# A change to a kernel

A Trainium2 kernel in raw Bass. Each change is traced through the code before it is run; then its result is given, and at the end why.

## The inputs

From the reference program:

~~~python
kernel_name = 'mk_adaln_d2_jaxref_r8_f45a03'
~~~

The reference program's inputs, by name, type and shape:

~~~text
L0_attn_data: float32 [1, 2048, 512]
L0_attn_mask: int32 [512, 512]
L0_attn_weight: float32 [512, 512]
L0_attn_bias: float32 [512]
L0_ffn_gate_w: float32 [1376, 512]
L0_ffn_up_w: float32 [1376, 512]
L0_ffn_down_w: float32 [512, 1376]
L0_ffn_gate_a: float32 [16, 512]
L0_ffn_gate_b: float32 [1376, 16]
L0_ffn_up_a: float32 [16, 512]
L0_ffn_up_b: float32 [1376, 16]
L0_ffn_down_a: float32 [16, 1376]
L0_ffn_down_b: float32 [512, 16]
L0_c: float32 [1, 512]
L0_wmod: float32 [512, 3072]
L1_attn_W_in: float32 [2048, 512]
L1_attn_conv_w: float32 [1024, 4]
L1_attn_conv_b: float32 [1024]
L1_attn_W_x: float32 [64, 1024]
L1_attn_W_dt: float32 [1024, 32]
L1_attn_b_dt: float32 [1024]
L1_attn_A_log: float32 [1024, 16]
L1_attn_D: float32 [1024]
L1_attn_W_out: float32 [512, 1024]
L1_ffn_base_W: float32 [512, 512]
L1_ffn_router_W: float32 [8, 512]
L1_ffn_lora_A: float32 [8, 512, 16]
L1_ffn_lora_B: float32 [8, 16, 512]
L1_c: float32 [1, 512]
L1_wmod: float32 [512, 3072]
~~~

## The kernel

This version passes the check below. Parts that the changes do not touch are left out, as marked.

~~~python
from contextlib import ExitStack
from concourse import mybir
F32 = mybir.dt.float32
F16 = mybir.dt.float16
I32 = mybir.dt.int32
U32 = mybir.dt.uint32
ALU = mybir.AluOpType
ACT = mybir.ActivationFunctionType
X = mybir.AxisListType.X
P = 128
T = 2048
D = 512
KD = D // P
HID = 1376
KH = -(-HID // P)
LORA = 16
NB = D // 32
CH = 256
TT = CH // P
NCH = T // CH
DI = 1024
KI = DI // P
NS = 16
RDT = 32
TAPS = 4
NE = 8
ER = NE * LORA
RA = NE + ER
WS = 64.0
DG = 4
NDG = KI // DG
AHEAD = 4
STEPS = NDG * NS
LN_EPS = 1e-5
RMS_EPS = 1e-6
DTB_AT = {0: (4, 5), 1: (6, 7)}
# ... lines 37 to 54 stand in the diff
    return k * per + (j + 1)
def build(nc, A, out):
    with ExitStack() as ctx:
        def sb(name, shape, dt=F32, c=ctx):
            return c.enter_context(nc.sbuf_tensor(name, shape, dt))
        def ps(name, shape, c):
            return c.enter_context(nc.psum_tensor(name, shape, F32))
# ... lines 62 to 68 stand in the diff
        wo_l = sb("wo_l", [P, KI, D], F16)
# ... lines 70 to 73 left out
        wx_h = sb("wx_h", [P, KI, RDT + 2 * NS], F16)
        wx_l = sb("wx_l", [P, KI, RDT + 2 * NS], F16)
        ra_h = sb("ra_h", [P, KD, RA], F16)
        ra_l = sb("ra_l", [P, KD, RA], F16)
# ... lines 78 to 94 stand in the diff
            w0_l = sb("w0_l", [P, KD, D], F16, layer0)
            g_h = sb("g_h", [P, KD, HID], F16, layer0)
            g_l = sb("g_l", [P, KD, HID], F16, layer0)
            u_h = sb("u_h", [P, KD, HID], F16, layer0)
# ... lines 99 to 114 left out
def setup(nc, A, W, c, sb, ps, sems):
    SLOTS = 3
# ... lines 117 to 128 left out
    sgn = sb("sgn", [P, D], F32, c)
# ... lines 130 to 132 left out
    ps_lora = ps("ps_lora", [P, 2048], c)
    ps_mod = ps("ps_mod", [P, 2, D], c)
    ps_mask = ps("ps_mask", [P, D], c)
    ps_row = ps("ps_row", [P, D], c)
    S = sems("cvec_loaded silu_c_done silu_cb_done wmod_0 wmod_1 wmod_used mod_step mod_done "
             "stage_0 stage_1 stage_2 stage_pre stage_hi stage_lo lora_loaded lora_zero lora_hi lora_split lora_mm blk_loaded bias_mm "
             "mask_sums mask_mm bias_loaded row_step", c)
# ... lines 140 to 142 left out
    def piece(kind, no, src, rows, high, low, parts, ln=None):
# ... lines 144 to 170 left out
    N = len(pieces)
    kinds = [x[0] for x in pieces]
    before = {3: ((0, 0),), 4: ((0, 1),), 5: ((0, 3),), 6: ((0, 4),), 7: ((0, 2),), 8: ((0, 5),), 9: ((1, 0),), 11: ((1, 1),),
              13: ((1, 2),), 15: ((1, 3),), 16: ((1, 4),), 17: ((1, 5),)}
    mods = [m for n in range(N) for m in before.get(n, ())]
# ... lines 176 to 200 left out
        for n, (kind, _, cols, rows, src, _) in enumerate(pieces):
# ... lines 202 to 290 left out
    def _(act):
# ... lines 292 to 300 left out
        for n in range(1, N):
            kind, _, _, rows, _, cuts = pieces[n]
# ... lines 303 to 311 left out
            for a, b, high, low, col in cuts:
                src = stage[0:rows, n % SLOTS, a:b]
# ... lines 314 to 319 left out
    def _(dve):
# ... lines 321 to 325 left out
        for l in range(2):
            last = nc.vector.tensor_copy(silu_cb[:, l], silu_c[:, l, :].unsqueeze(2).to_broadcast([P, KD, P]))
        last.then_inc(S["silu_cb_done"], 1)
        step = [0]
        def stepped(op):
            op.then_inc(S["mod_step"], 1)
            step[0] += 1
            dve.wait_ge(S["mod_step"], step[0])
        def diagonal(dst, src, tiles):
            stepped(nc.vector.tensor_tensor(picked[:, 0:tiles], src.rearrange("p (m q) -> p m q", q=P),
                                            W["ident"][:].unsqueeze(1).to_broadcast([P, tiles, P]), ALU.mult))
            return nc.vector.tensor_reduce(dst, picked[:, 0:tiles], X, ALU.add)
        def adaln(m):
# ... lines 339 to 342 left out
            src = ps_mod[:, i % 2]
            if q in (2, 5):
                dst = W["mod0"][:, q // 3, :] if l == 0 else gate1[:, q // 3, :]
# ... lines 346 to 349 left out
                nc.vector.scalar_tensor_tensor(dst, sgn[:], 1.0, dst, ALU.subtract, ALU.mult).then_inc(S["mod_done"], 1)
                return
            ln = q // 3
            dst = (W["shift0"], W["scale0"], shift, scale)[2 * l + q % 3][:, ln]
            if q % 3 == 0:
                op = diagonal(dst, src, KD)
                if l:
                    stepped(op)
                    op = nc.vector.tensor_copy(shift_b[:, ln], dst.unsqueeze(2).to_broadcast([P, KD, P]))
            else:
                stepped(diagonal(dst, src, KD))
# ... lines 361 to 366 stand in the diff
                dve.wait_ge(S["bias_mm"], bias_no[n])
# ... lines 368 to 383 stand in the diff
                low = lora_s[at:at + LORA, r % 2, j, 0:w]
                nc.vector.scalar_tensor_tensor(low, lora_f[at:at + LORA, j * lora_widths[r][0]:j * lora_widths[r][0] + w], WS, low, ALU.mult, ALU.subtract)\
                  .then_inc(S["lora_split"], 1)
        def low_part(n):
            _, _, _, rows, _, cuts = pieces[n]
# ... lines 389 to 394 left out
        for n in range(N):
# ... lines 396 to 406 left out
            kind, no, cols, rows, _, cuts = pieces[n]
            dve.wait_ge(stage_in[n % SLOTS], 16 * (n // SLOTS + 1))
            st = stage[0:rows, n % SLOTS, 0:cols]
# ... lines 410 to 439 left out
def products(pe, out, left, right, first=True, last=True):
    n = len(left)
    for k, ((lh, ll), (rh, rl)) in enumerate(zip(left, right)):
        pe.matmul(out, lh, rh, start=(first and k == 0), stop=False)
        pe.matmul(out, lh, rl, start=False, stop=False)
        mm = pe.matmul(out, ll, rh, start=False, stop=(last and k == n - 1))
    return mm
def layer_0(nc, A, x2_dram, W, c, sb, ps, sems):
# ... lines 448 to 458 left out
    RING = 3
# ... lines 460 to 468 left out
    ps_o = ps("ps_o", [P, TT, D], c)
    S = sems("x_loaded xb_done stats_done aggr_done veps_done rstd_done norm_done hT_done t_mm t_hi t_lo "
             "lin_mm o_used x1_done x1r_done gu_mm sil_done hid_done hid_hi hid_lo down_mm x2_done x2_stored met_dve met_pool", c)
# ... lines 472 to 474 left out
    ga, gb = W["mod0"][:, 0, :], W["mod0"][:, 1, :]
# ... lines 476 to 600 left out
            nc.gpsimd.tensor_tensor(veps[:], mv[:, :, 1], W["epsilon"][:], ALU.add).then_inc(S["veps_done"], 1)
# ... lines 602 to 630 left out
    def _(dve):
# ... lines 632 to 651 left out
        def hidden(k, m):
            rows = hid_rows(m)
# ... lines 654 to 704 left out
        for m in range(KH):
            hidden(NCH - 1, m)
        for t in range(TT):
            add_swiglu(NCH - 1, t, True)
def layer_1(nc, A, x2_dram, bt_dram, out, W, c, sb, ps, sems):
    xa = sb("xn", [P, TT, D], F32, c)
# ... lines 711 to 725 stand in the diff
    xw = sb("xw", [P, 2, TAPS - 1 + CH], F32, c)
    th = sb("th", [P, 2, CH], F32, c)
# ... lines 728 to 733 stand in the diff
    ssn = sb("ssn", [P, TT, RDT + 2 * NS], F32, c)
    c_cur = sb("c_cur", [P, TT, NS], F32, c)
# ... lines 736 to 753 stand in the diff
    mv = sb("mv1", [P, TT, 2], F32, c)
    veps = sb("veps1", [P, TT], F32, c)
    rstd = sb("rstd1", [P, TT], F32, c)
    rl = sb("rl", [P, TT, RA], F32, c)
    top = sb("top", [P, TT, 8], F32, c)
    top_at = sb("top_at", [P, TT, 8], U32, c)
    at = sb("at", [P, TT, 2], F32, c)
# ... lines 761 to 765 left out
    mid = y32[:, 0].rearrange("p (t w) -> p t w", w=ER)
    mid_h = sb("mid_h", [P, TT, P], F16, c)
    mid_l = sb("mid_l", [P, TT, P], F16, c)
    ps_a = ps("ps_a", [P, DG, CH], c)
    ps_h = ps("ps_h", [P, TT, D], c)
# ... lines 771 to 783 stand in the diff
    b_in = (S["b_0"], S["b_1"], S["b_2"], S["b_3"])
    BQ = NS // 4
# ... lines 786 to 796 stand in the diff
        return ps_m[:, m % 3, 0:CH] if m % 3 < 2 else ps_s[:, 0:CH]
    def turned_at(i, use, t):
        return (i * USES + use) * TT + (t + 1)
# ... lines 800 to 817 stand in the diff
                    sp.wait_ge(S["dbu_done"], (n - 1) * STEPS + (NS + BQ * q + BQ))
# ... lines 819 to 824 stand in the diff
                    sp.wait_ge(S["t3_mm"], n * TT)
# ... lines 826 to 850 left out
    def at_slot(table, s, lag=1):
        return table.get(s - lag, ())
    @block.tensor
    def _(pe):
# ... lines 855 to 859 left out
        def turn_in(n, t, dst, t_mm, norm):
            pe.wait_ge(norm, n * TT + (t + 1))
            for k in range(KD):
                tr = pe.transpose(dst[:, k * P:(k + 1) * P], xa[:, t, k * P:(k + 1) * P], W["ident"][:])
# ... lines 864 to 885 left out
        def gate_tile(n, m):
# ... lines 887 to 892 left out
            elif m < 6:
                pe.wait_ge(S["dt_abs"], value(n, KI, m + 2))
            else:
                pe.wait_ge(S["gate_sg"], n * KI + (m - 1))
# ... lines 897 to 904 stand in the diff
            elif m in (4, 5):
# ... lines 906 to 908 left out
            if m == 0:
                pe.wait_ge(S["tsb_done"], n + 1)
            pe.matmul(ps_m[:, m % 2, 0:CH], w_dt[:, m * P:(m + 1) * P], tsb[0:RDT, :], start=True, stop=True)\
                .then_inc(S["dt_mm"], 1)
        def wx(n):
            pe.wait_ge(S["u_done"], n * KI + (KI - 1))
            pe.wait_ge(S["u_lo"], n * KI + KI)
            for t in range(TT):
                tok = slice(t * P, (t + 1) * P)
                mm = products(pe, ps_m[:, 0, t * 64:(t + 1) * 64], [(u_h[:, k, tok], u_l[:, k, tok]) for k in range(KI)],
                              [(W["wx_h"][:, k], W["wx_l"][:, k]) for k in range(KI)])
            mm.then_inc(S["wx_mm"], 1)
        def turn_tsb(n):
            take_s(S["tsb_done"], n + 1)
# ... lines 923 to 952 stand in the diff
            if m % DG == 0:
                pe.wait_ge(S["hT_used"], turned_at(i, use_of_step(NS - 1 if m == 0 else STEPS - 1), TT - 1))
            for t in range(TT):
                tr = pe.transpose(ps_s[:, t * P:(t + 1) * P], acc[:, t, m * P:(m + 1) * P], W["ident"][:])
            tr.then_inc(S["y_mm"], 1)
        def out_projection(p, q, first):
            t, part = q // 4, q % 4
            if t == 0:
                pe.wait_ge(S["y_lo"], p * KI + 2 * (part + 1))
# ... lines 962 to 968 left out
            mm = products(pe, ps_o[:], [(y_h[:, k, tok], y_l[:, k, tok]) for k in ks],
                          [(W["wo_h"][:, k], W["wo_l"][:, k]) for k in ks], part == 0, part == 3)
            if part == 3:
                mm.then_inc(S["wo_mm"], 1)
        def router(p):
            for t in range(TT):
# ... lines 975 to 982 stand in the diff
            pe.wait_ge(S["mid_done"], p + 1)
            for t in range(TT):
                tr = pe.transpose(ps_s[:, t * P:(t + 1) * P], mid[:, t, :], W["ident"][:])
            tr.then_inc(S["mid_mm"], 1)
        def experts(p, q):
# ... lines 988 to 991 left out
            if part == 0:
# ... lines 993 to 996 left out
                products(pe, ps_o[:], left[:2], right[:2], True, False)
# ... lines 998 to 1012 stand in the diff
# ... lines 1013 to 1048 left out
                if p is not None and s == MID_AT:
                    turn_mid(p)
# ... lines 1051 to 1058 stand in the diff
        for m in range(KI):
# ... lines 1060 to 1087 left out
        pe.wait_ge(S["t4_lo"], NCH * TT)
# ... lines 1089 to 1093 left out
    def _(act):
        def exps(i, s, first):
            g, st = s // NS, s % NS
            if st == 0:
                act.wait_ge(S["dt_done"], i * 2 + (g + 1))
# ... lines 1099 to 1111 stand in the diff
              .then_inc(hi, 1)
        def x_in(n, m, first):
            act.wait_ge(S["x_mm"], value(n, KI, m))
            if not (first and m < 2):
                act.wait_ge(S["conv_pe"], n * KI + (m - 1))
            nc.scalar.activation(xw[:, m % 2, 0:TAPS - 1], hist[:, m], ACT.Copy).then_inc(S["xw_done"], 1)
# ... lines 1118 to 1123 left out
        def x_tanh(n, m, first):
# ... lines 1125 to 1129 left out
            nc.scalar.activation(th[:, m % 2], x_bank(m), ACT.Tanh).then_inc(S["tanh_done"], 1)
        def u_high(n, m):
            act.wait_ge(S["u_done"], value(n, KI, m))
            nc.scalar.activation(u_h[:, m], u[:, m], ACT.Copy).then_inc(S["u_hi"], 1)
        def gate_tanh(i, m, first=False):
            act.wait_ge(S["gate_mm"], value(i, KI, m))
# ... lines 1136 to 1139 left out
            nc.scalar.activation(th[:, m % 2], ps_m[:, m % 2, 0:CH], ACT.Tanh, scale=0.5 / WS).then_inc(S["gate_th"], 1)
# ... lines 1141 to 1149 stand in the diff
            act.wait_ge(S["dt_abs"], n * KI + (g + 1) * DG)
            nc.scalar.activation(ab[:], ab[:], ACT.Exp, scale=-1.0).then_inc(S["dt_exp"], 1)
            act.wait_ge(S["dt_exp"], n * 2 + (g + 1))
            nc.scalar.activation(ab[:], ab[:], ACT.Ln, bias=1.0).then_inc(S["dt_ln"], 1)
# ... lines 1154 to 1161 left out
        def ssm_in(n):
            act.wait_ge(S["wx_mm"], n + 1)
            nc.scalar.activation(ssm[:].rearrange("p t w -> p (t w)"), ps_m[:, 0, 0:TT * 64], ACT.Copy, scale=1.0 / WS)\
# ... lines 1165 to 1174 stand in the diff
              .then_inc(S["rl_done"], 1)
        def router_exp(p):
            act.wait_ge(S["gap_done"], p + 1)
            nc.scalar.activation(e2[:], gap[:], ACT.Exp).then_inc(S["e2_done"], 1)
        def mid_high(p):
            act.wait_ge(S["mid_mm"], p + 1)
            nc.scalar.activation(mid_h[:].rearrange("p t w -> p (t w)"), ps_s[:, 0:TT * P], ACT.Copy).then_inc(S["mid_hi"], 1)
        def keep_c(i, first):
            if not first:
                act.wait_ge(S["hT_used"], i * (USES * TT))
            act.wait_ge(S["ssn_done"], i * 2 + 2)
            nc.scalar.activation(c_cur[:], ssn[:, :, RDT + NS:], ACT.Copy).then_inc(S["c_done"], 1)
        def others(i, p, n, first, s):
# ... lines 1188 to 1222 left out
            if n is not None:
                for m in at_slot(GA_AT, s):
                    gate_tanh(n, m)
                for m in at_slot(DTA_AT, s):
# ... lines 1227 to 1233 stand in the diff
        def iteration(i, p, n, first):
# ... lines 1235 to 1248 stand in the diff
            high(0, t, S["t3_mm"], S["t3_hi"], h3_h, ps_s)
# ... lines 1250 to 1279 left out
    def _(pool):
        def db(i, s, first):
            g, st = s // NS, s % NS
            if st % BQ == 0 and g == 0:
                pool.wait_ge(b_in[st // BQ], i * 16 + 16)
            if st == 0:
                pool.wait_ge(S["dtu_done"], i * 2 + (g + 1))
            if not (first and s < AHEAD):
# ... lines 1288 to 1293 stand in the diff
            pool.wait_ge(ve, n + 1)
            nc.gpsimd.tensor_tensor(rstd[:], veps[:], W["mhalf"][:, 0:TT], ALU.pow).then_inc(rs, 1)
        def u_low(n, m):
            pool.wait_ge(S["u_hi"], value(n, KI, m))
# ... lines 1298 to 1304 stand in the diff
                                    W["mhalf"][:, 0:TT * 3], ALU.pow).then_inc(S["rms_done"], 1)
        def dt_add(n, g):
            pool.wait_ge(S["dt_ln"], n * 2 + (g + 1))
# ... lines 1308 to 1315 stand in the diff
            nc.gpsimd.tensor_scalar(e2p[:], e2[:], 1.0, None, ALU.add).then_inc(S["e2p_done"], 1)
# ... lines 1317 to 1321 left out
            pool.wait_ge(S["at_done"], p + 1)
            pool.sem_inc(S["met_pool"], 1)
# ... lines 1324 to 1337 left out
        def others(i, p, n, first, s):
# ... lines 1339 to 1347 left out
            if n is not None:
                for m in at_slot(XT_AT, s, 7):
# ... lines 1350 to 1362 stand in the diff
            if n is not None and s == 30:
                dt_u(n, 0)
# ... lines 1365 to 1370 stand in the diff
        inv_std(0, S["aggr_a"], S["veps_a"], S["rstd_a"])
# ... lines 1372 to 1386 left out
    @block.vector
# ... lines 1388 to 1399 stand in the diff
            g, st, use = s // NS, s % NS, use_of_step(s)
            for t in range(TT):
                dve.wait_ge(S["hT_done"], turned_at(i, use, t))
                dve.wait_ge(S["hT_used"], i * (USES * TT) + (use * TT + t - 1))
                part = acc[:, t, g * DG * P:(g + 1) * DG * P]
# ... lines 1405 to 1411 stand in the diff
                dve.wait_ge(S["hT_done"], turned_at(i, use, t))
                nc.vector.tensor_copy(acc[:, t, g * DG * P:(g + 1) * DG * P], ps_h[:, t]).then_inc(S["hT_used"], 1)
        def statistics(n, src, st, ag):
            for t in range(TT):
                nc.vector.bn_stats(stats[:, t], src[:, t]).then_inc(st, 1)
            for t in range(TT):
                dve.wait_ge(st, n * TT + (t + 1))
                dve.sem_inc(S["met_dve"], 1)
# ... lines 1420 to 1433 left out
        def make_sg(i, m, first=False):
# ... lines 1435 to 1438 left out
        def mean_squares(n):
# ... lines 1440 to 1442 left out
            nc.vector.tensor_reduce(msq[:, :, 0:1], ssn[:, :, 0:RDT].unsqueeze(2), X, ALU.add).then_inc(S["ms_done"], 1)
# ... lines 1444 to 1446 left out
            nc.vector.tensor_scalar(mse[:, :, 0:1], msq[:, :, 0:1], 1.0 / RDT, RMS_EPS, ALU.mult, ALU.add).then_inc(S["me_done"], 1)
            nc.vector.tensor_scalar(mse[:, :, 1:3], msq[:, :, 1:3], 1.0 / NS, RMS_EPS, ALU.mult, ALU.add).then_inc(S["me_done"], 1)
        def rms_apply(n):
            dve.wait_ge(S["rms_done"], n + 1)
            nc.vector.tensor_tensor(ssn[:, :, 0:RDT], ssm[:, :, 0:RDT], rms[:, :, 0:1].to_broadcast([P, TT, RDT]), ALU.mult)\
              .then_inc(S["ssn_done"], 1)
            nc.vector.tensor_tensor(ssn[:, :, RDT:].rearrange("p t (b s) -> p t b s", b=2),
                                    ssm[:, :, RDT:].rearrange("p t (b s) -> p t b s", b=2),
# ... lines 1455 to 1463 stand in the diff
            dve.wait_ge(S["x3_loaded"], p * 16 + 16)
            nc.vector.scalar_tensor_tensor(x3[:, t], ps_o[:], 1.0 / WS, x3[:, t], ALU.mult, ALU.add).then_inc(S["x3_done"], 1)
        def choose(p):
            dve.wait_ge(S["rl_done"], p + 1)
            dve.sem_inc(S["met_dve"], 1)
            for t in range(TT):
                nc.vector.max(top[:, t], rl[:, t, 0:NE]).then_inc(S["top_done"], 1)
            for t in range(TT):
# ... lines 1472 to 1479 stand in the diff
                                    mid_h[:].rearrange("p t w -> p (t w)"), ALU.subtract).then_inc(S["mid_lo"], 1)
        def add_experts(p, t):
            dve.wait_ge(S["base_mm"], value(p, TT, t))
            nc.vector.scalar_tensor_tensor(x3[:, t], ps_o[:], 1.0 / WS, x3[:, t], ALU.mult, ALU.add).then_inc(S["out_done"], 1)
# ... lines 1484 to 1502 stand in the diff
                        make_y(p, m, False)
                if n is not None and s == 2:
                    normalise(n, xa, S["rstd_a"], S["norm_a"])
                for m in at_slot(GB_AT, s, 2):
                    make_sg(i, m, first)
                if n is not None:
                    for t in at_slot(T3_AT, s):
                        low(n, t, S["t3_hi"], S["t3_lo"], h3_h, h3_l, ps_s)
                if p is not None and s == 7:
# ... lines 1512 to 1521 stand in the diff
                if n is not None:
# ... lines 1523 to 1529 stand in the diff
                if n is not None and s == WX_AT + 2:
                    rms_apply(n)
                if p is not None and s == RA_AT + 2:
                    choose(p)
                if p is not None and s == MID_AT + 2:
                    mid_low(p)
                if p is not None:
# ... lines 1537 to 1556 stand in the diff
        dve.wait_ge(S["zeros_done"], 2)
# ... lines 1558 to 1589 left out
def kernel(**inputs):
# ... lines 1591 to 1593 left out
    I = {k: np.asarray(v) for k, v in inputs.items()}
# ... lines 1595 to 1619 left out
    A, feed = {}, {}
    for name, a in arrays.items():
        a = np.ascontiguousarray(a)
        feed[f"in_{name}"] = a
        A[name] = nc.dram_tensor(f"in_{name}", a.shape, mybir.dt.from_np(a.dtype), kind="ExternalInput").ap()
    for name in ("mask", "w0", "wmod0", "wmod1", "W_out", "base_W", "W_x", "router_A"):
        A[name] = A[name].rearrange("(k p) n -> p k n", p=P)
    for name in ("gate_w", "up_w", "W_in"):
        A[name] = A[name].rearrange("(k p) n -> k p n", p=P)
# ... lines 1629 to 1632 left out
~~~

## The check

Each version is built for the chip and then run in the instruction-level simulator with its race detector on. The run must end, and the outputs must be finite and agree with the reference within bounds. A version can fail by a data race, a semaphore race, a deadlock, NaN or inf, wrong values, a read of memory that it has not written, or a refusal by the build. The simulator fills memory that was never written with NaN and refuses most reads of bytes that still belong to an earlier tile.

## Change 1, to the kernel above

~~~diff
--- before.py
+++ after.py
@@ -37,18 +37,18 @@
 YB_AT = {0: (4,), 1: (5,), 2: (6,), 3: (7,)}
 GB_AT = {2: (4, 5), 4: (6, 7)}
 T3_AT = {5: (0,), 6: (1,)}
-UB_AT = 7
+KC = 4
 XT_AT = {8 + m: (m,) for m in range(KI)}
 WO_AT = {0: (0,), 1: (1,), 5: (2,), 6: (3,), 7: (4, 5), 8: (6, 7)}
-T4_AT = {17: (0,), 19: (1,)}
+T4_AT = {13: (0,), 16: (1,)}
 YA_AT = {18: (0,), 19: (1,), 20: (2,), 21: (3,)}
 WX_AT = 21
-RA_AT = 22
+RA_AT = 19
 GA_AT = {22: (0,), 23: (1,), 27: (2,), 28: (3,)}
 TSB_AT = 24
 DTA_AT = {25: (0, 1), 26: (2, 3)}
-MID_AT = 27
-BASE_AT = {24: (0,), 29: (1,), 30: (2, 3)}
+MID_AT = 26
+BASE_AT = {23: (0,), 28: (1,), 29: (2,), 30: (3,)}
 def hid_rows(m):
     return min(P, HID - m * P)
 def value(k, per, j):
@@ -62,7 +62,7 @@
         def sems(names, c=ctx):
             return {n: c.enter_context(nc.semaphore(n)) for n in names.split()}
         x2_dram = nc.dram_tensor("x2_scratch", (T, D), F32, kind="Internal").ap()
-        bt_dram = nc.dram_tensor("bt_scratch", (NCH, 1, NS * CH), F32, kind="Internal").ap()
+        bt_dram = nc.dram_tensor("bt_scratch", (NCH, 1, (NS + KC) * CH), F32, kind="Internal").ap()
         wi_h = sb("wi_h", [P, KD, 2 * DI], F16)
         wi_l = sb("wi_l", [P, KD, 2 * DI], F16)
         wo_h = sb("wo_h", [P, KI, D], F16)
@@ -78,17 +78,13 @@
         ident = sb("ident", [P, P])
         mhalf = sb("mhalf", [P, 8])
         epsilon = sb("epsilon", [P, TT])
-        ones = sb("ones", [1, CH], F16)
+        ones = sb("ones", [P, CH], F16)
         b_in = sb("b_in", [P, KI])
-        gb_h = sb("gb_h", [1, DI], F16)
-        gb_l = sb("gb_l", [1, DI], F16)
-        bb_h = sb("bb_h", [1, D], F16)
-        bb_l = sb("bb_l", [1, D], F16)
-        rb_h = sb("rb_h", [1, RA], F16)
-        rb_l = sb("rb_l", [1, RA], F16)
+        rows = sb("rows", [P, DI], F16)
+        rb = sb("rb", [2, RA], F16)
         W = {"wi_h": wi_h, "wi_l": wi_l, "wo_h": wo_h, "wo_l": wo_l, "ba_h": ba_h, "ba_l": ba_l, "lb_h": lb_h, "lb_l": lb_l,
              "wx_h": wx_h, "wx_l": wx_l, "ra_h": ra_h, "ra_l": ra_l, "ident": ident, "mhalf": mhalf,
-             "epsilon": epsilon, "ones": ones, "b_in": b_in, "gb_h": gb_h, "gb_l": gb_l, "bb_h": bb_h, "bb_l": bb_l, "rb_h": rb_h, "rb_l": rb_l}
+             "epsilon": epsilon, "ones": ones, "b_in": b_in, "gb": rows[0:2, :], "cb": rows[32:34, :], "bb": rows[64:66, 0:D], "rb": rb[:]}
         W.update(sems("const_loaded mhalf_set bias_done"))
         with ExitStack() as layer0:
             w0_h = sb("w0_h", [P, KD, D], F16, layer0)
@@ -361,6 +357,10 @@
                 op = nc.vector.tensor_scalar(dst, dst, 1.0, WS if l else 1.0, ALU.add, ALU.mult)
             op.then_inc(S["mod_done"], 1)
             dve.wait_ge(S["mod_done"], i + 1)
+        def split_row(dst, src, high):
+            stepped(nc.vector.tensor_scalar(high, src, WS, None, ALU.mult))
+            stepped(nc.vector.scalar_tensor_tensor(dst, src, WS, high, ALU.mult, ALU.subtract))
+            return nc.vector.tensor_copy(dst[0:1], high[0:1])
         def biases(n):
             kind = kinds[n]
             if n == last_win:
@@ -368,16 +368,15 @@
                 dve.wait_ge(S["mod_done"], len(mods))
                 for m in range(0, KI, KD):
                     stepped(diagonal(W["b_in"][:, m:m + KD], ps_lora[:, m * P:(m + KD) * P], KD))
-                stepped(nc.vector.tensor_scalar(W["gb_h"][:], ps_lora[0:1, DI:2 * DI], WS, None, ALU.mult))
-                nc.vector.scalar_tensor_tensor(W["gb_l"][:], ps_lora[0:1, DI:2 * DI], WS, W["gb_h"][:], ALU.mult, ALU.subtract)\
-                  .then_inc(W["bias_done"], 1)
+                split_row(W["gb"], ps_lora[0:2, DI:2 * DI], sgn[0:2].bitcast(F16)).then_inc(W["bias_done"], 1)
             if kind in ("base", "ra"):
                 dve.wait_ge(S["bias_mm"], bias_no[n])
-                w = RA if kind == "ra" else D
-                row_h, row_l = (W["rb_h"], W["rb_l"]) if kind == "ra" else (W["bb_h"], W["bb_l"])
-                stepped(nc.vector.tensor_scalar(row_h[:], ps_row[0:1, 0:w], WS, None, ALU.mult))
-                nc.vector.scalar_tensor_tensor(row_l[:], ps_row[0:1, 0:w], WS, row_h[:], ALU.mult, ALU.subtract)\
-                  .then_inc(S["row_step"], 1)
+                dve.wait_ge(S["mod_done"], len(mods))
+                if kind == "ra":
+                    op = split_row(W["rb"], ps_row[0:2, 0:RA], sgn[0:2].bitcast(F16)[:, 0:RA])
+                else:
+                    op = split_row(W["bb"], ps_row[64:66, 0:D], sgn[64:66].bitcast(F16)[:, 0:D])
+                op.then_inc(S["row_step"], 1)
         def split_lora(r):
             dve.wait_ge(S["lora_hi"], 2 * (r + 1))
             for j, (at, w) in enumerate(zip((64, 32), lora_widths[r])):
@@ -711,15 +710,11 @@
     x3 = sb("x3", [P, TT, D], F32, c)
     h3_h = sb("h3_h", [P, KD, CH], F16, c)
     h3_l = sb("h3_l", [P, KD, CH], F16, c)
-    taps_raw = sb("taps_raw", [P, KI, TAPS + 1], F32, c)
     taps = sb("taps", [P, KI, TAPS + 1], F32, c)
     d_vec = sb("d_vec", [P, KI], F32, c)
     diag_t = sb("diag_t", [P, KI, TAPS, P], F32, c)
-    cb_h = sb("cb_h", [1, DI], F16, c)
-    cb_l = sb("cb_l", [1, DI], F16, c)
     b_dt = sb("b_dt", [P, KI], F32, c)
     w_dt = sb("w_dt", [RDT, DI], F32, c)
-    a_log = sb("a_log", [P, KI, NS], F32, c)
     a_neg = sb("a_neg", [P, KI, NS], F32, c)
     expert = sb("expert", [P, NE], F32, c)
     hist = sb("hist", [P, KI, TAPS - 1], F32, c)
@@ -728,6 +723,8 @@
     u = sb("u", [P, KI, CH], F32, c)
     u_h = sb("uu_h", [P, KI, CH], F16, c)
     u_l = sb("uu_l", [P, KI, CH], F16, c)
+    RING = 3
+    YR = 3
     h4_h = sb("h4_h", [P, KD, CH], F16, c)
     h4_l = sb("h4_l", [P, KD, CH], F16, c)
     ssm = sb("ssm", [P, TT, RDT + 2 * NS], F32, c)
@@ -736,18 +733,20 @@
     msq = sb("msq", [P, TT, 3], F32, c)
     mse = sb("mse", [P, TT, 3], F32, c)
     rms = sb("rms", [P, TT, 3], F32, c)
-    tsb = sb("tsb", [RDT + NS, CH], F32, c)
+    tsb = sb("tsb", [RDT + NS + KC, CH], F32, c)
     b_all = sb("b_all", [P, NS, CH], F32, c)
+    c_all = sb("c_all", [P, KC, CH], F32, c)
     ab = sb("ab", [P, DG, CH], F32, c)
     dt = sb("dt", [P, KI, CH], F32, c)
     dtu = sb("dtu", [P, KI, CH], F32, c)
     sg = sb("sg", [P, KI, CH], F32, c)
     dbu = sb("dbu", [P, AHEAD, DG, CH], F32, c)
-    h = sb("h", [P, 2, DG, CH], F32, c)
+    h = sb("h", [P, RING, DG, CH], F32, c)
     carry = sb("carry", [P, STEPS, DG], F32, c)
     acc = sb("acc", [P, TT, DI], F32, c)
-    cb_raw = acc[0:1, 0, :]
-    y32 = sb("y32", [P, 2, CH], F32, c)
+    cb_raw = acc[32:34, 0, :]
+    cb_high = u_h[32:34, 0:KD].rearrange("p k n -> p (k n)")
+    y32 = sb("y32", [P, YR, CH], F32, c)
     y_h = sb("y_h", [P, KI, CH], F16, c)
     y_l = sb("y_l", [P, KI, CH], F16, c)
     stats = sb("stats1", [P, TT, 6], F32, c)
@@ -771,13 +770,13 @@
     ps_m = ps("ps_m", [P, 2, D], c)
     ps_s = ps("ps_s", [P, D], c)
     ps_o = ps("ps_o1", [P, D], c)
-    S = sems("w1_loaded taps_done diag_done aexp_done aneg_done zeros_done cbh_done cbl_done "
+    S = sems("w1_loaded taps_done diag_done aexp_done aneg_done zeros_done cbh_done cbl_done cb_done "
              "xa_loaded x3_loaded stats_a aggr_a veps_a rstd_a norm_a "
              "stats_b aggr_b veps_b rstd_b norm_b "
              "t3_mm t3_hi t3_lo gate_mm gate_th gate_sg x_mm xw_done conv_pe tanh_done u_done u_hi u_lo wx_mm "
              "ssm_done sq_done ms_done me_done rms_done ssn_done tsb_mm tsb_done bt_stored b_0 b_1 b_2 b_3 "
              "du_done dt_mm dt_abs dt_exp dt_ln dt_done dtu_done c_done "
-             "exp_half dbu_done scan_half carry_done hT_done hT_used "
+             "exp_half dbu_done scan_half carry_done hT_done hT_used init_done hc_done hc_used c_in "
              "y_mm y_done y_hi y_lo wo_mm x3_done t4_mm t4_hi t4_lo ra_mm rl_done "
              "top_done top_at_done at_done gap_done e2_done e2p_done w1_done w2_done m1_done m2_done wd_done "
              "mid_done mid_mm mid_hi mid_lo base_mm out_done out_stored met_dve met_pe met_pool", c)
@@ -786,11 +785,15 @@
     LASTC = NCH - 1
     x2_v = x2_dram.rearrange("(c t p) d -> c p t d", p=P, t=TT)
     out_v = out.rearrange("a (c t p) d -> c p (a t) d", p=P, t=TT)
-    USES = STEPS + NDG
+    USES = NDG * (NS - KC + 1)
+    def on_pool(s):
+        return s % NS < KC
     def use_of_step(s):
-        return s + 1 + (s >= UB_AT)
-    def use_of_init(g):
-        return g * (UB_AT + 1)
+        return (s // NS) * (NS - KC + 1) + s % NS - KC + 1
+    def use_of_start(g):
+        return g * (NS - KC + 1)
+    def on_pool_before(i, s):
+        return i * (NDG * KC) + (s // NS) * KC + min(s % NS, KC)
     def half_at(i, s, half):
         return (i * STEPS + s) * 2 + (half + 1)
     def x_bank(m):
@@ -800,18 +803,18 @@
     block = c.enter_context(nc.Block())
     @block.sync
     def _(sp):
-        sp.dma_start(taps_raw[:], A["conv"]).then_inc(S["w1_loaded"], 16)
-        sp.dma_start(cb_raw, A["conv_row"]).then_inc(S["w1_loaded"], 16)
+        sp.dma_start(taps[:], A["conv"]).then_inc(S["w1_loaded"], 16)
+        sp.dma_start(cb_raw, A["conv_row"].to_broadcast([2, DI])).then_inc(S["w1_loaded"], 16)
         sp.dma_start(d_vec[:], A["D"]).then_inc(S["w1_loaded"], 16)
         sp.dma_start(b_dt[:], A["b_dt"]).then_inc(S["w1_loaded"], 16)
         sp.dma_start(w_dt[:], A["W_dt"]).then_inc(S["w1_loaded"], 16)
-        sp.dma_start(a_log[:], A["A_log"]).then_inc(S["w1_loaded"], 16)
+        sp.dma_start(a_neg[:], A["A_log"]).then_inc(S["w1_loaded"], 16)
         sp.dma_start(expert[:], A["expert"]).then_inc(S["w1_loaded"], 16)
         def load_xa(n):
             sp.dma_start(xa[:], x2_v[n]).then_inc(S["xa_loaded"], 16)
         def spread_b(n, first):
             sp.wait_ge(S["tsb_done"], n + 1)
-            sp.dma_start(bt_dram[n].rearrange("a (s t) -> (a s) t", s=NS), tsb[RDT:RDT + NS, :]).then_inc(S["bt_stored"], 16)
+            sp.dma_start(bt_dram[n].rearrange("a (s t) -> (a s) t", s=NS + KC), tsb[RDT:RDT + NS + KC, :]).then_inc(S["bt_stored"], 16)
             sp.wait_ge(S["bt_stored"], n * 16 + 16)
             for q in range(4):
                 if not first:
@@ -819,6 +822,11 @@
                 sp.dma_start(b_all[:, BQ * q:BQ * q + BQ, :],
                              bt_dram[n][:, BQ * q * CH:(BQ * q + BQ) * CH].to_broadcast([P, BQ * CH])
                              .rearrange("p (s t) -> p s t", s=BQ)).then_inc(b_in[q], 16)
+                if q == 0:
+                    if not first:
+                        sp.wait_ge(S["hc_done"], n * (NDG * KC))
+                    sp.dma_start(c_all[:], bt_dram[n][:, NS * CH:].to_broadcast([P, KC * CH])
+                                 .rearrange("p (s t) -> p s t", s=KC)).then_inc(S["c_in"], 16)
         def iteration(i, p, n, first, second):
             if n is not None:
                 if first or second:
@@ -897,8 +905,7 @@
             cols = slice(DI + m * P, DI + (m + 1) * P)
             dst = ps_m[:, m % 2, 0:CH]
             products(pe, dst, [(W["wi_h"][:, k, cols], W["wi_l"][:, k, cols]) for k in range(KD)], h3, True, False)
-            pe.matmul(dst, W["gb_h"][:, m * P:(m + 1) * P], W["ones"][:], start=False, stop=False)
-            pe.matmul(dst, W["gb_l"][:, m * P:(m + 1) * P], W["ones"][:], start=False, stop=True).then_inc(S["gate_mm"], 1)
+            pe.matmul(dst, W["gb"][:, m * P:(m + 1) * P], W["ones"][0:2, :], start=False, stop=True).then_inc(S["gate_mm"], 1)
         def dt_tile(n, m):
             if m in (0, 1):
                 pe.wait_ge(S["gate_sg"], value(n, KI, m))
@@ -923,30 +930,44 @@
             pe.wait_ge(S["ssn_done"], n * 2 + 2)
             pe.sem_inc(S["met_pe"], 1)
             for t in range(TT):
-                tr = pe.transpose(ps_s[0:RDT + NS, t * P:(t + 1) * P], ssn[:, t, 0:RDT + NS], W["ident"][:])
+                tr = pe.transpose(ps_s[0:RDT + NS + KC, t * P:(t + 1) * P], ssn[:, t, 0:RDT + NS + KC], W["ident"][:])
             tr.then_inc(S["tsb_mm"], 1)
         def convolve(n, m):
             pe.wait_ge(S["xw_done"], n * (3 * KI) + (3 * m + 3))
             for tap in range(TAPS):
                 pe.matmul(x_bank(m), diag_t[:, m, tap], xw[:, m % 2, tap:tap + CH], start=(tap == 0), stop=False)
-            pe.matmul(x_bank(m), cb_h[:, m * P:(m + 1) * P], W["ones"][:], start=False, stop=False)
-            pe.matmul(x_bank(m), cb_l[:, m * P:(m + 1) * P], W["ones"][:], start=False, stop=True).then_inc(S["conv_pe"], 1)
+            pe.matmul(x_bank(m), W["cb"][:, m * P:(m + 1) * P], W["ones"][32:34, :], start=False, stop=True)\
+                .then_inc(S["conv_pe"], 1)
         def bank_free(i, use, t, first):
             if not (first and use == 0):
                 pe.wait_ge(S["hT_used"], i * (USES * TT) + (use * TT + t - 1))
         def init_acc(i, g, first):
             pe.wait_ge(S["du_done"], i * NDG + (g + 1))
             for t in range(TT):
-                bank_free(i, use_of_init(g), t, first)
+                bank_free(i, use_of_start(g), t, first)
                 for j in range(DG):
-                    tr = pe.transpose(ps_h[:, t, j * P:(j + 1) * P], ab[:, j, t * P:(t + 1) * P], W["ident"][:])
-                tr.then_inc(S["hT_done"], 1)
-        def turn_h(i, s, first):
+                    tr = pe.matmul(ps_h[:, t, j * P:(j + 1) * P], ab[:, j, t * P:(t + 1) * P], W["ident"][:], is_transpose=True,
+                                   start=(j == 0), stop=False, skip_group_check=True)
+            tr.then_inc(S["init_done"], 1)
+        def add_h(i, s):
+            last = s % NS == KC - 1
+            pe.wait_ge(S["hc_done"], on_pool_before(i, s) + 1)
+            for t in range(TT):
+                for j in range(DG):
+                    tr = pe.matmul(ps_h[:, t, j * P:(j + 1) * P], h[:, s % RING, j, t * P:(t + 1) * P], W["ident"][:],
+                                   is_transpose=True, start=False, stop=last, skip_group_check=True)
+                if last:
+                    tr.then_inc(S["hT_done"], 1)
+            if last:
+                pe.sem_inc(S["hc_used"], 1)
+            else:
+                tr.then_inc(S["hc_used"], 1)
+        def turn_h(i, s):
             pe.wait_ge(S["scan_half"], half_at(i, s, 1))
             for t in range(TT):
-                bank_free(i, use_of_step(s), t, first)
+                bank_free(i, use_of_step(s), t, False)
                 for j in range(DG):
-                    tr = pe.transpose(ps_h[:, t, j * P:(j + 1) * P], h[:, s % 2, j, t * P:(t + 1) * P], W["ident"][:])
+                    tr = pe.transpose(ps_h[:, t, j * P:(j + 1) * P], h[:, s % RING, j, t * P:(t + 1) * P], W["ident"][:])
                 tr.then_inc(S["hT_done"], 1)
         def turn_y(i, m):
             take_s(S["y_done"], value(i, KI, m))
@@ -975,8 +996,7 @@
                 tok = slice(t * P, (t + 1) * P)
                 products(pe, ps_o[:, t * RA:(t + 1) * RA], [(h4_h[:, k, tok], h4_l[:, k, tok]) for k in range(KD)],
                          [(W["ra_h"][:, k], W["ra_l"][:, k]) for k in range(KD)], True, False)
-                pe.matmul(ps_o[:, t * RA:(t + 1) * RA], W["ones"][:, 0:P], W["rb_h"][:], start=False, stop=False)
-                mm = pe.matmul(ps_o[:, t * RA:(t + 1) * RA], W["ones"][:, 0:P], W["rb_l"][:], start=False, stop=True)
+                mm = pe.matmul(ps_o[:, t * RA:(t + 1) * RA], W["ones"][0:2, 0:P], W["rb"], start=False, stop=True)
             mm.then_inc(S["ra_mm"], 1)
         def turn_mid(p):
             take_s(S["mid_lo"], p + 1)
@@ -998,15 +1018,18 @@
                 return
             pe.wait_ge(S["mid_lo"], p + 1)
             products(pe, ps_o[:], left[2:], right[2:], False, False)
-            pe.matmul(ps_o[:], W["ones"][:, 0:P], W["bb_h"][:], start=False, stop=False)
-            pe.matmul(ps_o[:], W["ones"][:, 0:P], W["bb_l"][:], start=False, stop=True).then_inc(S["base_mm"], 1)
+            pe.matmul(ps_o[:], W["ones"][64:66, 0:P], W["bb"], start=False, stop=True).then_inc(S["base_mm"], 1)
         def iteration(i, p, n, first, second):
             for s in range(STEPS):
-                if s == 0:
-                    init_acc(i, 0, first)
-                if s == UB_AT:
-                    init_acc(i, 1, first)
-                turn_h(i, s, first)
+                st = s % NS
+                if st == 0:
+                    init_acc(i, s // NS, first and s == 0)
+                if st == KC + 1:
+                    turn_h(i, s - 1)
+                elif st == KC + 2:
+                    turn_h(i, s - 1)
+                elif st > KC + 2:
+                    turn_h(i, s)
                 for m in DTB_AT.get(s, ()):
                     dt_tile(i, m)
                 if p is not None:
@@ -1051,8 +1074,12 @@
                 if p is not None:
                     for q in BASE_AT.get(s, ()):
                         experts(p, q)
+                if 1 <= st <= KC:
+                    add_h(i, s - 1)
+                if st == KC + 2:
+                    turn_h(i, s)
         pe.wait_ge(S["diag_done"], KI * TAPS)
-        pe.wait_ge(S["cbl_done"], 1)
+        pe.wait_ge(S["cb_done"], 1)
         pe.wait_ge(S["w1_loaded"], 16 * 7)
         for t in range(TT):
             turn_in_a(0, t)
@@ -1099,13 +1126,18 @@
             for half in range(2):
                 if not (first and s == 0):
                     act.wait_ge(S["scan_half"], i * (2 * STEPS) + (2 * s + half - 1))
+                if half:
+                    if s:
+                        keep_state(i, s - 1)
+                    elif not first:
+                        keep_state(i - 1, STEPS - 1)
                 for j in (2 * half, 2 * half + 1):
                     m = g * DG + j
                     ex = nc.scalar.activation(ps_a[:, j], dt[:, m], ACT.Exp, scale=a_neg[:, m, st:st + 1])
                 ex.then_inc(S["exp_half"], 1)
         def keep_state(i, s):
             act.wait_ge(S["scan_half"], half_at(i, s, 1))
-            nc.scalar.activation(carry[:, s, :], h[:, s % 2, :, CH - 1], ACT.Copy).then_inc(S["carry_done"], 1)
+            nc.scalar.activation(carry[:, s, :], h[:, s % RING, :, CH - 1], ACT.Copy).then_inc(S["carry_done"], 1)
         def high(n, t, mm, hi, dst, src):
             act.wait_ge(mm, n * TT + (t + 1))
             nc.scalar.activation(dst[:, :, t * P:(t + 1) * P], src[:].rearrange("p (k q) -> p k q", k=KD), ACT.Copy)\
@@ -1141,9 +1173,9 @@
         def dt_abs(n, m, first=False):
             act.wait_ge(S["dt_mm"], value(n, KI, m))
             if m == DG:
-                act.wait_ge(S["hT_done"], turned_at(n, use_of_init(0), TT - 1))
+                act.wait_ge(S["init_done"], n * NDG + 1)
             if m == 0 and not first:
-                act.wait_ge(S["hT_done"], turned_at(n - 1, use_of_init(1), TT - 1))
+                act.wait_ge(S["init_done"], n * NDG)
             nc.scalar.activation(dt[:, m], ps_m[:, m % 2, 0:CH], ACT.Relu, bias=b_dt[:, m:m + 1])
             nc.scalar.activation(ab[:, m % DG], ps_m[:, m % 2, 0:CH], ACT.Abs, bias=b_dt[:, m:m + 1]).then_inc(S["dt_abs"], 1)
         def dt_log(n, g):
@@ -1165,10 +1197,10 @@
               .then_inc(S["ssm_done"], 1)
         def tsb_in(n):
             act.wait_ge(S["tsb_mm"], n + 1)
-            nc.scalar.activation(tsb[:], ps_s[0:RDT + NS, 0:CH], ACT.Copy).then_inc(S["tsb_done"], 1)
+            nc.scalar.activation(tsb[:], ps_s[0:RDT + NS + KC, 0:CH], ACT.Copy).then_inc(S["tsb_done"], 1)
         def y_high(i, m):
             act.wait_ge(S["y_done"], value(i, KI, m))
-            nc.scalar.activation(y_h[:, m], y32[:, m % 2], ACT.Copy).then_inc(S["y_hi"], 1)
+            nc.scalar.activation(y_h[:, m], y32[:, m % YR], ACT.Copy).then_inc(S["y_hi"], 1)
         def router_in(p):
             act.wait_ge(S["ra_mm"], p + 1)
             nc.scalar.activation(rl[:].rearrange("p t w -> p (t w)"), ps_o[:, 0:TT * RA], ACT.Copy, scale=1.0 / WS)\
@@ -1227,7 +1259,7 @@
                     dt_abs(n, m)
                 if s == 28:
                     dt_log(n, 0)
-            if p is not None and s == RA_AT + 3:
+            if p is not None and s == RA_AT + 4:
                 router_exp(p)
             if p is not None and s == MID_AT + 1:
                 mid_high(p)
@@ -1235,14 +1267,10 @@
             for s in range(STEPS):
                 exps(i, s, first)
                 if s:
-                    keep_state(i, s - 1)
-                elif not first:
-                    keep_state(i - 1, STEPS - 1)
-                if s:
                     others(i, p, n, first, s - 1)
             others(i, p, n, first, STEPS - 1)
         act.wait_ge(S["w1_loaded"], 16 * 7)
-        nc.scalar.activation(a_neg[:], a_log[:], ACT.Exp).then_inc(S["aexp_done"], 1)
+        nc.scalar.activation(a_neg[:], a_neg[:], ACT.Exp).then_inc(S["aexp_done"], 1)
         act.wait_ge(S["aneg_done"], 1)
         act.wait_ge(S["zeros_done"], 2)
         for t in range(TT):
@@ -1288,6 +1316,12 @@
                 pool.wait_ge(S["scan_half"], i * (2 * STEPS) + 2 * (s - AHEAD + 1))
             nc.gpsimd.tensor_tensor(dbu[:, s % AHEAD], dtu[:, g * DG:(g + 1) * DG],
                                     b_all[:, st, :].unsqueeze(1).to_broadcast([P, DG, CH]), ALU.mult).then_inc(S["dbu_done"], 1)
+        def weigh_h(i, s):
+            if s == 0:
+                pool.wait_ge(S["c_in"], i * 16 + 16)
+            pool.wait_ge(S["carry_done"], i * STEPS + s + 1)
+            nc.gpsimd.tensor_tensor(h[:, s % RING], h[:, s % RING], c_all[:, s % NS, :].unsqueeze(1).to_broadcast([P, DG, CH]),
+                                    ALU.mult).then_inc(S["hc_done"], 1)
         def inv_std(n, aggr, ve, rs):
             pool.wait_ge(aggr, n * TT + TT)
             nc.gpsimd.tensor_tensor(veps[:], mv[:, :, 1], W["epsilon"][:], ALU.add).then_inc(ve, 1)
@@ -1298,7 +1332,7 @@
             nc.gpsimd.tensor_tensor(u_l[:, m], u[:, m], u_h[:, m], ALU.subtract).then_inc(S["u_lo"], 1)
         def y_low(i, m):
             pool.wait_ge(S["y_hi"], value(i, KI, m))
-            nc.gpsimd.tensor_tensor(y_l[:, m], y32[:, m % 2], y_h[:, m], ALU.subtract).then_inc(S["y_lo"], 1)
+            nc.gpsimd.tensor_tensor(y_l[:, m], y32[:, m % YR], y_h[:, m], ALU.subtract).then_inc(S["y_lo"], 1)
         def rms_pow(n):
             pool.wait_ge(S["me_done"], n * 2 + 2)
             nc.gpsimd.tensor_tensor(rms[:].rearrange("p t w -> p (t w)"), mse[:].rearrange("p t w -> p (t w)"),
@@ -1308,8 +1342,9 @@
             grp = slice(g * DG, (g + 1) * DG)
             nc.gpsimd.tensor_tensor(dt[:, grp], dt[:, grp], ab[:], ALU.add).then_inc(S["dt_done"], 1)
         def gap_of(p):
-            pool.wait_ge(S["top_done"], p * TT + TT)
+            pool.wait_ge(S["top_at_done"], p * TT + TT)
             nc.gpsimd.tensor_tensor(gap[:], top[:, :, 1], top[:, :, 0], ALU.subtract).then_inc(S["gap_done"], 1)
+            nc.gpsimd.tensor_copy(at[:], top_at[:, :, 0:2]).then_inc(S["at_done"], 1)
         def weigh(p):
             pool.wait_ge(S["e2_done"], p + 1)
             pool.sem_inc(S["met_pool"], 1)
@@ -1350,13 +1385,13 @@
                     u_low(n, m)
             for m in at_slot(YA_AT, s, 4):
                 y_low(i, m)
-            if p is not None and s == 17:
+            if p is not None and s == 11:
                 inv_std(p, S["aggr_b"], S["veps_b"], S["rstd_b"])
             if n is not None and s == 24:
                 rms_pow(n)
             if p is not None and s == RA_AT + 3:
                 gap_of(p)
-            if p is not None and s == RA_AT + 5:
+            if p is not None and s == RA_AT + 6:
                 weigh(p)
             if n is not None and s == 29:
                 dt_add(n, 0)
@@ -1365,6 +1400,8 @@
         def iteration(i, p, n, first):
             for s in range(STEPS):
                 db(i, s, first)
+                if s >= AHEAD - 1 and on_pool(s - (AHEAD - 1)):
+                    weigh_h(i, s - (AHEAD - 1))
                 if s:
                     others(i, p, n, first, s - 1)
             others(i, p, n, first, STEPS - 1)
@@ -1388,12 +1425,18 @@
     def _(dve):
         def scans(i, s, first):
             dve.wait_ge(S["dbu_done"], value(i, STEPS, s))
-            if not (first and s < 2):
-                dve.wait_ge(S["carry_done"], i * STEPS + (s - 1))
+            if not (first and s < RING):
+                dve.wait_ge(S["carry_done"], i * STEPS + (s - RING + 1))
+                old = (s - RING) % STEPS
+                k = i if s >= RING else i - 1
+                if on_pool(old):
+                    dve.wait_ge(S["hc_used"], on_pool_before(k, old) + 1)
+                else:
+                    dve.wait_ge(S["hT_done"], turned_at(k, use_of_step(old), TT - 1))
             for half in range(2):
                 dve.wait_ge(S["exp_half"], half_at(i, s, half))
                 for j in (2 * half, 2 * half + 1):
-                    op = nc.vector.tensor_tensor_scan(h[:, s % 2, j], ps_a[:, j], dbu[:, s % AHEAD, j],
+                    op = nc.vector.tensor_tensor_scan(h[:, s % RING, j], ps_a[:, j], dbu[:, s % AHEAD, j],
                                                       carry[:, s, j:j + 1], ALU.mult, ALU.add)
                 op.then_inc(S["scan_half"], 1)
         def add_state(i, s):
@@ -1405,7 +1448,7 @@
                 nc.vector.scalar_tensor_tensor(part, ps_h[:, t], c_cur[:, t, st:st + 1], part,
                                                ALU.mult, ALU.add).then_inc(S["hT_used"], 1)
         def start_acc(i, g, first):
-            use = use_of_init(g)
+            use = use_of_start(g)
             if not first:
                 dve.wait_ge(S["y_mm"], (i - 1) * KI + (g + 1) * DG)
             for t in range(TT):
@@ -1455,9 +1498,9 @@
                                     rms[:, :, 1:3].unsqueeze(3).to_broadcast([P, TT, 2, NS]), ALU.mult).then_inc(S["ssn_done"], 1)
         def make_y(i, m, first):
             dve.wait_ge(S["y_mm"], value(i, KI, m))
-            if not (first and m < 2):
-                dve.wait_ge(S["y_lo"], i * KI + (m - 1))
-            nc.vector.scalar_tensor_tensor(y32[:, m % 2], ps_s[:, 0:CH], 0.5 / WS, sg[:, m], ALU.mult, ALU.mult)\
+            if not (first and m < YR):
+                dve.wait_ge(S["y_lo"], i * KI + max(m - YR + 1, 0))
+            nc.vector.scalar_tensor_tensor(y32[:, m % YR], ps_s[:, 0:CH], 0.5 / WS, sg[:, m], ALU.mult, ALU.mult)\
               .then_inc(S["y_done"], 1)
         def add_out_projection(p, t):
             dve.wait_ge(S["wo_mm"], value(p, TT, t))
@@ -1472,8 +1515,6 @@
                 dve.wait_ge(S["top_done"], p * TT + (t + 1))
                 dve.sem_inc(S["met_dve"], 1)
                 nc.vector.max_index(top_at[:, t], top[:, t], rl[:, t, 0:NE]).then_inc(S["top_at_done"], 1)
-            dve.wait_ge(S["top_at_done"], p * TT + TT)
-            nc.vector.tensor_copy(at[:], top_at[:, :, 0:2]).then_inc(S["at_done"], 1)
         def mid_low(p):
             dve.wait_ge(S["mid_hi"], p + 1)
             nc.vector.tensor_tensor(mid_l[:].rearrange("p t w -> p (t w)"), ps_s[:, 0:TT * P],
@@ -1484,19 +1525,22 @@
         def iteration(i, p, n, first, second):
             for s in range(STEPS):
                 scans(i, s, first)
-                if s == 0 and not first:
-                    add_state(i - 1, STEPS - 1)
-                if s == 1:
-                    start_acc(i, 0, first)
+                st = s % NS
+                if st == 0 and not (first and s == 0):
+                    add_state(i if s else i - 1, (s - 1) % STEPS)
+                if st == KC + 1:
+                    start_acc(i, s // NS, first)
                 if n is not None and s == 1:
                     dve.wait_ge(S["xa_loaded"], n * 16 + 16)
                     statistics(n, xa, S["stats_a"], S["aggr_a"])
                 if n is not None:
                     for m in at_slot(XT_AT, s, 4):
                         make_u(n, m)
-                if s == 1:
+                if s == KC + 2:
                     dve.wait_ge(S["c_done"], i + 1)
-                if s:
+                if st == KC + 2:
+                    add_state(i, s - 2)
+                if st > KC + 2:
                     add_state(i, s - 1)
                 if p is not None:
                     for m in at_slot(YB_AT, s):
@@ -1512,10 +1556,10 @@
                     add_out_projection(p, 0)
                 if p is not None and s == 9:
                     add_out_projection(p, 1)
-                if p is not None and s == 14:
+                if p is not None and s == 10:
                     dve.wait_ge(S["x3_done"], p * TT + TT)
                     statistics(p, x3, S["stats_b"], S["aggr_b"])
-                if p is not None and s == 16:
+                if p is not None and s == 12:
                     normalise(p, x3, S["rstd_b"], S["norm_b"])
                 for m in at_slot(YA_AT, s):
                     make_y(i, m, first)
@@ -1523,7 +1567,7 @@
                     for m in at_slot(GA_AT, s, 2):
                         make_sg(n, m)
                 if p is not None:
-                    for t in at_slot(T4_AT, s):
+                    for t in at_slot(T4_AT, s, 2):
                         low(p, t, S["t4_hi"], S["t4_lo"], h4_h, h4_l, ps_o)
                 if n is not None and s == WX_AT + 1:
                     mean_squares(n)
@@ -1537,20 +1581,22 @@
                     for q in at_slot(BASE_AT, s):
                         if q % 2:
                             add_experts(p, q // 2)
-                if s == UB_AT:
-                    start_acc(i, 1, first)
+                if st == KC + 2:
+                    add_state(i, s - 1)
         nc.vector.memset(hist[:], 0.0).then_inc(S["zeros_done"], 1)
         nc.vector.memset(carry[:], 0.0).then_inc(S["zeros_done"], 1)
         dve.wait_ge(S["w1_loaded"], 16 * 7)
-        nc.vector.tensor_scalar(taps[:], taps_raw[:], 0.5, None, ALU.mult).then_inc(S["taps_done"], 1)
+        nc.vector.tensor_scalar(taps[:], taps[:], 0.5, None, ALU.mult).then_inc(S["taps_done"], 1)
         dve.wait_ge(S["taps_done"], 1)
         for m in range(KI):
             for tap in range(TAPS):
                 nc.vector.tensor_scalar(diag_t[:, m, tap], W["ident"][:], taps[:, m, tap:tap + 1], None, ALU.mult)\
                   .then_inc(S["diag_done"], 1)
-        nc.vector.tensor_scalar(cb_h[:], cb_raw, 0.5, None, ALU.mult).then_inc(S["cbh_done"], 1)
+        nc.vector.tensor_scalar(cb_high, cb_raw, 0.5, None, ALU.mult).then_inc(S["cbh_done"], 1)
         dve.wait_ge(S["cbh_done"], 1)
-        nc.vector.scalar_tensor_tensor(cb_l[:], cb_raw, 0.5, cb_h[:], ALU.mult, ALU.subtract).then_inc(S["cbl_done"], 1)
+        nc.vector.scalar_tensor_tensor(W["cb"], cb_raw, 0.5, cb_high, ALU.mult, ALU.subtract).then_inc(S["cbl_done"], 1)
+        dve.wait_ge(S["cbl_done"], 1)
+        nc.vector.tensor_copy(W["cb"][0:1], cb_high[0:1]).then_inc(S["cb_done"], 1)
         dve.wait_ge(S["aexp_done"], 1)
         nc.vector.tensor_scalar(a_neg[:], a_neg[:], -1.0, None, ALU.mult).then_inc(S["aneg_done"], 1)
         dve.wait_ge(S["taps_done"], 1)
~~~

### Trace

**Step 1. Inventory.**
- Schedule tables: `T4_AT` 13/16, `RA_AT` 19, `MID_AT` 26, `BASE_AT` 23/28/29/30; `UB_AT` gone; `KC = 4`.
- `bt_dram` holds `NS + KC` rows.
- `ones` becomes [P, CH]; bias rows move into `rows` (partitions 0, 32, 64) and `rb`.
- Setup: `split_row`, scratch in `sgn`, new `mod_done` wait.
- Layer 1: `taps`, `a_neg` in place; `cb_raw`, `cb_high` at partitions 32:34; `RING` 3 for `h`, `YR` 3 for `y32`; `c_all`; `tsb` 52 rows.
- Semaphores `cb_done`, `init_done`, `hc_done`, `hc_used`, `c_in`.
- `USES` 26; PE `init_acc`, `add_h`, `turn_h`; ACT `keep_state` moved inside `exps`.
- Pool `weigh_h`, `at` copy moved to Pool; DVE `scans`, `start_acc`, `add_state` reordered.

**Step 2. Use numbers.** `use_of_start` gives 0 and 13. `use_of_step(4)` = 1, `(15)` = 12, `(20)` = 14, `(31)` = 25. One iteration has 26 uses, 52 counts. `hT_done` rises only in the last `add_h` (s%16 = 3) and in `turn_h`. `hT_used` rises in `start_acc` and `add_state`. DVE order is start, 4 and 5 (both at st 6), 6 at st 7, up to 15 at the next st 0. PE order is the same. `init_acc` for g = 1 waits for 25 + t, which is `add_state` of step 15. The counts agree.

**Step 3. PSUM accumulation.** Each t is one 2 KiB bank of 512 fp32. `start=(j == 0)` clears the bank's bits; j = 1..3 have no start, find clear bits and overwrite. `add_h` uses `start=False` on set bits, so it adds. The Trainium skill's PSUM page says a 1- or 2-byte transpose never accumulates, but these are fp32, and it records that an fp32 transpose sets the bits. Nothing else writes `ps_h` meanwhile. How the builder treats `is_transpose` with `start=False` is not printed; the flag is passed with `skip_group_check=True`.

**Step 4. Ring of three when STEPS is 32.** 32 mod 3 is 2, so step 0 (slot 0) overwrites step 30's slot, while the code names `old = 29`. Is step 30 still being read? DVE ran `add_state(i, 30)` at s = 31, which waited for `hT_done` of both halves of step 30. ACT's `keep_state(30)` stands before the half-1 activations of `exps(31)`, and ACT is FIFO, so the `exp_half` that `scans(31)` awaited covers it. Step 1 (slot 1) overwrites step 31: DVE's step 0 runs `add_state(i - 1, 31)`, and `exps(i, 0)` half 1 follows `keep_state(i - 1, 31)`. Step 2 takes slot 2 from step 29. No open overwrite remains at the seam.

**Step 5. Slots inside an iteration.** `scans(4)` needs `hc_used` ≥ 2, `scans(5)` ≥ 3, `scans(6)` ≥ 4; `scans(7)` needs `hT_done` for step 4. `weigh_h` waits for `carry_done` of its step, after both scan halves and the carry copy, before rewriting `h`. `add_h` waits for `hc_done`.

**Step 6. `pe.sem_inc(S["hc_used"], 1)` on the last `add_h`.** A sequencer increment can fire while the matmuls are in flight, as the skill's PSUM page warns. Can `scans(6)` overwrite slot 0 while PE reads step 3? DVE ran `start_acc` at st 5, waiting for `hT_done` of t = 0 and t = 1, attached to the last matmuls of each bank. So the data are ordered. Can that increment stand in for the third, which `scans(5)` awaits? In principle the fourth could arrive before `add_h(2)` completes, since `add_h(3)` waits for Pool's fourth product, not for `add_h(2)`. In practice `hc_done` 4 comes a whole scan, carry copy and Pool multiply after product 3. Whether the checker orders a PE `sem_inc` behind earlier PE completions is not shown. This stays the leading suspicion.

**Step 7. Deadlock.** PE's end of step s (st 1..4) needs Pool's step s + 2, hence Pool's `others(s)`. DVE `scans(s + 2)` needs that PE point. For s = 4, Pool step 6 needs scans 2 and `carry_done` for step 3; that copy is in ACT's `exps(4)`, which needs scans 3; scans 3 needs only `add_h(0)`. Printed Pool work at s = 17..20 is `u_low` from DVE four to seven slots back, so no cycle. At st 6, PE's closing `turn_h(6)` needs `add_state(5)` at the end of DVE step 6, whose bank comes from PE's opening `turn_h(5)`. That advances.

**Step 8. `c_all` and `tsb`.** Columns 48..51 of `ssn` are the first four C states, the ones `c_cur` begins with; the transpose fills 52 partitions and the ACT copy reads 52. The DMA waits for `bt_stored`. Its overwrite waits for `hc_done` ≥ 8n, all eight products of iteration n - 1. Pool waits for `c_in` at s = 0 only, which serves both groups.

**Step 9. Bias rows.** Rows 0:2, 32:34 and 64:66 match `ones` on the same start partitions, 32-aligned. Row 0 gets high and row 1 low; each dependent step in `split_row` waits on `mod_step`. In SBUF terms `sgn[64:66]` and `rows[64:66]` share a quadrant. Does the new wait on `mod_done` stall DVE? The call order is left out; the `last_win` branch already waits for the same total. The `ones` fill is also left out. `cb_done` gates PE, and `cb_high` is overwritten by ACT only after a convolution.

**Step 10. `y32` and `mid`.** m = 3 now sits in slot 0, where `mid` lies. `y_low(3)` runs on Pool at s = 25, ahead of `weigh` at s = 25, and it waited for `y_hi`. Before it writes `mid`, `weigh` waits for increments of its own Pool instructions, `e2p_done` first and `wd_done` last, all issued after `y_low(3)`, so that read has completed. `make_y` for m ≥ 3 waits for `y_lo` count m - 2; for m < 3, all of the previous iteration.

**Step 11. Router chain.** Norm at 12, turns at 13 and 16, `low` at 15 and 18, router 19, choose 21, gap 22, exp 23, weigh 25, mid 26, high 27, low 28, expert 28. `ps_o` users stay in sequence. `at` is made on Pool after `top_at_done`.

**Step 12. Other reuse and space.** `ab` is protected by `init_done` n·2 + 1 and n·2. Removed bytes per partition are 160 + 512 + 4096 + 4096 + 2048 + 544 = 11456; added are 2048 + 272 + 4096 + 4096 + 1024 = 11536. Growth is 80 bytes, and the total cannot be formed.

**Step 13. Weighing.** No certain fault appears. The riskiest access is the scan overwriting `h` slot 0, closed by `start_acc`'s `hT_done` waits; the seam is closed by `add_state` and the moved `keep_state`. The first failure, if any, would be a semaphore race on `hc_used`, then a refusal by the build. The forecast is a pass.

Verdict before the run: it passes the check (chance of passing: 66 in 100).

### Result

The version failed with a semaphore race.

~~~text
SemaphoreRace: PE (I-2810) increments semaphore 217:hc_used from 3 to 4 and is not ordered after DVE (I-9434)'s wait for it >= 3, which can be met by PE (I-2772) (incremented it to 3) and also by this update: on hardware the wait may pass after either.
~~~

## Trying a fix

Step 6 found it: the closing `pe.sem_inc(S["hc_used"], 1)` is I-2810, raising `hc_used` from 3 to 4, unordered behind I-2772, the third increment that DVE's wait in `scans(5)` (I-9434) counts. The increment must follow the `hT_done` completion of `add_h(3)`.

~~~diff
--- before.py
+++ after.py
@@ -960,4 +960,5 @@
                     tr.then_inc(S["hT_done"], 1)
             if last:
+                pe.wait_ge(S["hT_done"], turned_at(i, use_of_step(s), TT - 1))
                 pe.sem_inc(S["hc_used"], 1)
             else:
~~~

The new wait asks for count 2 of use 0, or of use 13 in the second group, which the matmuls just issued supply, so PE cannot block on others. Matmuls complete in order, so the fourth increment follows the third and also the reads of `h`. No count or space changes. What remains is a fault hidden behind this first race, in the accumulation, the router chain or the bias rows. Chance of passing: 77 in 100.

The patched version passed the check.

The run confirms that the added wait closes the race and that PE does not block on it; the patched version was not run on a chip. It cures the fault and keeps the whole change. "must follow the `hT_done` completion of `add_h(3)`" is too strong: `hc_used` at the third count of the group would order the increment too. PE gives up issuing further work while those transposes finish.

## Why change 1 failed

The deciding rule is on the Trainium skill's PSUM page: a sequencer instruction waits for dispatch, not completion. Before the change, `h` was released only through `hT_done` and `carry_done`, whose increments are attached to engine instructions, and no `sem_inc` took part. A chip could be harmed: `scans(5)` writes slot 5 % 3 = 2, the slot `add_h(2)` reads. Part of PE's step 4, which stands between `add_h(2)` and `add_h(3)`, is left out, and how often the timing allows the overlap was not measured.

The trace in hindsight. Step 6 asked the right question, "the fourth could arrive before `add_h(2)` completes", and then let "In practice `hc_done` 4 comes a whole scan, carry copy and Pool multiply after product 3" stand against it. No wait enforces that delay (`scans(3)` needs only `hc_used` 1, so it and its carry copy may precede product 3), and it would separate Pool's products, not PE's work: PE may reach `add_h(2)` late, with `hc_done` already 4, and dispatch both sets of transposes and the `sem_inc` before the first set completes. `scans(5)` has no `hT_done` wait to cover slot 2.

The step checked slot 0 (closed by `start_acc`, correctly), but step 13 then named slot 0 as the riskiest access instead of slot 2. Step 6's doubt whether the checker orders a `sem_inc` behind earlier PE completions is answered by the message; for the chip, the skill page it had cited already gave the answer. The byte sums of step 12 and the use counts of step 2 recount correctly, and the patched version showed no second fault. Step 7's "four to seven slots back" is wrong, without bearing on the result: `make_u` takes lag 4 and `u_low` lag 7 of `XT_AT`, three slots apart.

To carry over. Where one semaphore mixes increments attached to engine instructions with a sequencer `sem_inc` on the same engine, check whether the `sem_inc` can stand in for an earlier attached count. A long usual delay does not order them. The `sem_inc` is safe when a wait or a drain puts it after the increments that were counted, or when it is ordered after the wait that counts them.
